# A change to a kernel

A Trainium2 kernel in Tile for eight cores. Each change is traced through the code before it is run; then its result is given, and at the end why.

## The reference

~~~python
import numpy as np
import jax
import jax.numpy as jnp
def _softmax(x, axis=-1):
    return jax.nn.softmax(x, axis=axis)
def _gelu(x):
    return jax.nn.gelu(x, approximate=True)
def _silu(x):
    return jax.nn.silu(x)
def _sigmoid(x):
    return jax.nn.sigmoid(x)
def _layernorm(x, axis=-1, eps=1e-05):
    m = jnp.mean(x, axis=axis, keepdims=True)
    v = jnp.var(x, axis=axis, keepdims=True)
    return (x - m) / jnp.sqrt(v + eps)
def _scatter_add(tgt, idx, src, axis=0):
    return tgt.at[idx].add(src)
def _segment_sum(src, seg, n):
    return jax.ops.segment_sum(src, seg, n)
kernel_name = 'mk_macaron_d1_jaxref_r8_5de910'
def setup_float32(seed: int=0):
    np.random.seed(seed)
    _w = jnp.asarray
    def _L0_attn_setup():
        import jax, jax.numpy as jnp
        import numpy as np
        BATCH, SEQ, D_MODEL, STATE_DIM = (8, 256, 128, 128)
        def _cayley_circulant_eigenvalues(a_params, n):
            half_n = n // 2
            a_full = jnp.zeros((n,), dtype=a_params.dtype)
            a_full = a_full.at[1:half_n].set(a_params[:half_n - 1])
            a_full = a_full.at[half_n + 1:].set(-a_params[:half_n - 1][::-1])
            omega = jnp.fft.fft(a_full).imag
            w2 = omega * omega
            denom = 1.0 + w2
            return ((1.0 - w2) / denom + 1j * (-2.0 * omega / denom)).astype(jnp.complex64)
        key = jax.random.key(0)
        k1, k2, k3, k4 = jax.random.split(key, 4)
        u = jax.random.normal(k1, (BATCH, SEQ, D_MODEL), dtype=jnp.float32)
        a_params = jax.random.normal(k2, (STATE_DIM // 2,), dtype=jnp.float32) * 0.1
        B_w = jax.random.normal(k3, (STATE_DIM, D_MODEL), dtype=jnp.float32) / np.sqrt(D_MODEL).astype(np.float32)
        C_w = jax.random.normal(k4, (D_MODEL, STATE_DIM), dtype=jnp.float32) / np.sqrt(STATE_DIM).astype(np.float32)
        D = jnp.zeros((D_MODEL,), dtype=jnp.float32)
        return {'u': u, 'a_params': a_params, 'B_w': B_w, 'C_w': C_w, 'D': D}
    _L0_attn_in = _L0_attn_setup()
    def _L0_ffn_setup():
        import jax, jax.numpy as jnp
        import numpy as np
        B, S, D = (4, 256, 128)
        E = 8
        F = 512
        T = B * S
        CAP = 160
        key = jax.random.key(0)
        k1, k2, k3, k4 = jax.random.split(key, 4)
        inputs = jax.random.normal(k1, (B, S, D), dtype=jnp.float32)
        gate_w = jax.random.normal(k2, (D, E), dtype=jnp.float32) / np.sqrt(D)
        w1 = jax.random.normal(k3, (E, D, F), dtype=jnp.float32) / np.sqrt(D)
        w2 = jax.random.normal(k4, (E, F, D), dtype=jnp.float32) / np.sqrt(F)
        return {'inputs': inputs, 'gate_w': gate_w, 'w1': w1, 'w2': w2}
    _L0_ffn_in = _L0_ffn_setup()
    _d = {'L0_attn_u': _L0_attn_in['u'], 'L0_attn_a_params': _L0_attn_in['a_params'], 'L0_attn_B_w': _L0_attn_in['B_w'], 'L0_attn_C_w': _L0_attn_in['C_w'], 'L0_attn_D': _L0_attn_in['D'], 'L0_ffn_gate_w': _L0_ffn_in['gate_w'], 'L0_ffn_w1': _L0_ffn_in['w1'], 'L0_ffn_w2': _L0_ffn_in['w2']}
    _x0 = _d['L0_attn_u']
    _d['L0_attn_u'] = jax.random.normal(jax.random.fold_in(jax.random.key(0), 1), (8, 512, 128), dtype=_x0.dtype)
    del _x0
    return _d
def reference_float32(L0_attn_u, L0_attn_a_params, L0_attn_B_w, L0_attn_C_w, L0_attn_D, L0_ffn_gate_w, L0_ffn_w1, L0_ffn_w2):
    def _L0_attn_ref(u, a_params, B_w, C_w, D):
        import jax, jax.numpy as jnp
        import numpy as np
        BATCH, SEQ, D_MODEL, STATE_DIM = (8, 256, 128, 128)
        def _cayley_circulant_eigenvalues(a_params, n):
            half_n = n // 2
            a_full = jnp.zeros((n,), dtype=a_params.dtype)
            a_full = a_full.at[1:half_n].set(a_params[:half_n - 1])
            a_full = a_full.at[half_n + 1:].set(-a_params[:half_n - 1][::-1])
            omega = jnp.fft.fft(a_full).imag
            w2 = omega * omega
            denom = 1.0 + w2
            return ((1.0 - w2) / denom + 1j * (-2.0 * omega / denom)).astype(jnp.complex64)
        n = B_w.shape[0]
        lambdas = _cayley_circulant_eigenvalues(a_params, n)
        Bu = jnp.einsum('bsd,nd->bsn', u, B_w)
        def step(h, bu_t):
            Wh = jnp.fft.ifft(lambdas * jnp.fft.fft(h.astype(jnp.float32))).real.astype(h.dtype)
            h_new = Wh + bu_t
            return (h_new, h_new)
        h0 = jnp.zeros((u.shape[0], n), dtype=u.dtype)
        _, hs = jax.lax.scan(step, h0, jnp.swapaxes(Bu, 0, 1))
        y = jnp.einsum('sbn,dn->bsd', hs, C_w) + D * u
        return y
    def _L0_ffn_ref(inputs, gate_w, w1, w2):
        import jax, jax.numpy as jnp
        import numpy as np
        B, S, D = (4, 256, 128)
        E = 8
        F = 512
        T = B * S
        CAP = 160
        tokens = inputs.reshape(-1, D)
        logits = tokens @ gate_w
        probs = jax.nn.softmax(logits, axis=-1)
        expert_idx = jnp.argmax(probs, axis=-1)
        mask1 = jax.nn.one_hot(expert_idx, E, dtype=tokens.dtype)
        pos = (jnp.cumsum(mask1, axis=0) - 1.0).astype(jnp.int32)
        sec_mask = mask1[:, :, None] * jax.nn.one_hot(pos, CAP, dtype=tokens.dtype)
        combine_weights = probs[:, :, None] * sec_mask
        expert_input = jnp.einsum('tec,td->ecd', sec_mask, tokens)
        h = jax.nn.relu(jnp.einsum('ecd,edf->ecf', expert_input, w1))
        expert_output = jnp.einsum('ecf,efd->ecd', h, w2)
        out = jnp.einsum('tec,ecd->td', combine_weights, expert_output)
        return out.reshape(inputs.shape)
    x = L0_attn_u
    x = x + 0.5 * _L0_ffn_ref(_layernorm(x, axis=-1), L0_ffn_gate_w, L0_ffn_w1, L0_ffn_w2)
    x = x + _L0_attn_ref(_layernorm(x, axis=-1), L0_attn_a_params, L0_attn_B_w, L0_attn_C_w, L0_attn_D)
    x = x + 0.5 * _L0_ffn_ref(_layernorm(x, axis=-1), L0_ffn_gate_w, L0_ffn_w1, L0_ffn_w2)
    return x
_drawn_inputs = setup_float32
def setup_float32(seed=0):
    import zlib
    import numpy as np
    out = dict(_drawn_inputs(seed))
    spreads = {'L0_attn_D': (0.0, 0.8)}
    factors = {}
    for name, (base, spread) in spreads.items():
        noise = np.random.default_rng([zlib.crc32(name.encode()), seed]).standard_normal(out[name].shape)
        drawn = base * np.exp(spread * noise) if base else spread * noise
        out[name] = jnp.asarray(drawn.astype(out[name].dtype))
    for name, factor in factors.items():
        out[name] = (out[name] * factor).astype(out[name].dtype)
    return out
def setup_inputs():
    return {k: jnp.asarray(v).astype(jnp.bfloat16) for k, v in setup_float32(0).items()}
def reference(**inputs):
    out = reference_float32(**{k: v.astype(jnp.float32) for k, v in inputs.items()})
    return jax.tree.map(lambda v: v.astype(jnp.bfloat16), out)
~~~

## The kernel

This version passes the check below. Parts that the changes do not touch are left out, as marked.

~~~python
from contextlib import ExitStack
import ml_dtypes
import numpy as np
import concourse.bass as bass
from concourse import mybir
BF = mybir.dt.bfloat16
F32 = mybir.dt.float32
F16 = mybir.dt.float16
ALU = mybir.AluOpType
AF = mybir.ActivationFunctionType
AX = mybir.AxisListType
CAP = 160
NE = 8
STEP = CAP + 1
def input_shard_spec():
    m = ("core_a", "core_b", "hbm")
    return {
        "L0_attn_u": (m, None, None),
        "L0_ffn_w1": (m, None, None),
        "L0_ffn_w2": (m, None, None),
    }
def _consts():
    i = np.arange(128)
    ident = np.eye(128)
    cen = np.eye(128) - 1.0 / 128
    tri = (i[:, None] <= i[None, :]).astype(np.float64)
    a2 = tri - 1.0
    a2m = a2 + 8192.0 * ident
    identm = -float(STEP) * ident
    slot = np.repeat(np.arange(1, CAP + 1), 2)[None, :].repeat(128, 0)
    swap = np.zeros((128, 128))
    for j in range(64):
        swap[j + 64, j] = -1.0
        swap[j, j + 64] = 1.0
    bf = np.concatenate([ident, cen, a2m, slot, a2, tri, identm, swap], 1).astype(ml_dtypes.bfloat16)
    n = i[:, None]
    k = np.arange(64)[None, :]
    ang = 2 * np.pi * ((n * k) % 128) / 128
    qre = np.cos(ang)
    qim = -np.sin(ang)
    qim[:, 0] = 1.0 - 2.0 * (i % 2)
    q1 = np.concatenate([qre, qim], 1)
    q2 = np.concatenate([qim, -qre], 1)
    pre = 2.0 / 128 * np.cos(ang)
    pre[:, 0] = 1.0 / 128
    pim = -2.0 / 128 * np.sin(ang)
    pim[:, 0] = (1.0 - 2.0 * (i % 2)) / 128
    p1 = np.concatenate([pre, pim], 1)
    p2 = np.concatenate([pim, -pre], 1)
    ssin = np.zeros((128, 128))
    nn = np.arange(1, 64)[:, None]
    s = -2.0 * np.sin(2 * np.pi * ((nn * k) % 128) / 128)
    ssin[0:63, :] = np.concatenate([s, s], 1)
    gs = np.zeros((128, 10))
    for e in range(8):
        gs[:, e] = -STEP * (8 - e) + i + 1
    for g in range(2):
        gs[:, 8 + g] = -STEP * (8 - i // 16) + 129 + 16 * g + i % 16
    w8 = np.tile(8.0 - np.arange(8), 4)[None, :].repeat(128, 0)
    fa = np.concatenate([ssin, gs, w8], 1).astype(np.float32)
    fq = np.concatenate([q1, q2, p1, p2], 1).astype(np.float32)
    pt = np.zeros((8, 128, 16), np.float32)
    for r in range(8):
        pt[r, :, 0] = 8 - r
        pt[r, :, 8:16] = (np.arange(8) < r).astype(np.float32)[None, :]
    return bf, fa, fq, pt
class K:
    pass
class Bank:
    def __init__(self):
        self.tile = None
        self.left = 0
        self.first = True
    def f32(self):
        return self.tile[:]
    def bf(self):
        return self.tile[:].bitcast(BF)
class Plan:
    HOP = 0.18
    SAME = {"V": 0.13, "A": 0.14, "G": 0.1, "P": 0.0, "S": 0.0}
    def __init__(self, avail):
        self.ops = []
        self.avail = dict(avail)
        self.writers, self.readers = {}, {}
    def op(self, eng, dur, fn, r=(), w=(), acc=(), lat=0.0):
        o = K()
        o.eng, o.fn, o.lat = eng, fn, lat
        o.dur = dur if isinstance(dur, dict) else {e: dur for e in eng}
        o.i = len(self.ops)
        o.deps, o.at = set(), 0.0
        for t in tuple(r):
            assert t in self.writers or t in self.avail, t
            o.deps |= set(self.writers.get(t, ()))
            o.at = max(o.at, self.avail.get(t, 0.0))
        for t in w:
            o.deps |= set(self.writers.get(t, ())) | set(self.readers.get(t, ()))
        for t in r:
            self.readers.setdefault(t, []).append(o.i)
        for t in w:
            self.writers.setdefault(t, []).append(o.i)
        for t in acc:
            self.writers.setdefault(t, []).append(o.i)
        o.banks = [t for t in {*r, *w, *acc} if isinstance(t, Bank)]
        for b in o.banks:
            b.left += 1
        self.ops.append(o)
    def run(self, t0, tiles, filler):
        ops = self.ops
        n = len(ops)
        succ = [[] for _ in ops]
        for o in ops:
            for d in o.deps:
                succ[d].append(o.i)
        rank = [0.0] * n
        for o in reversed(ops):
            tail = max((rank[k] for k in succ[o.i]), default=0.0)
            rank[o.i] = min(o.dur.values()) + o.lat + self.HOP + tail
        free = {e: t0 for e in "VAGPS"}
        banks = [(t0, t) for t in tiles]
        done = {}
        where = {}
        todo = set(range(n))
        waiting = {o.i: len(o.deps) for o in ops}
        ready = {i for i in todo if not waiting[i]}
        last_pe = t0
        while todo:
            best = None
            for i in ready:
                o = ops[i]
                fresh = [b for b in o.banks if b.tile is None]
                if len(fresh) > len(banks):
                    continue
                at = o.at
                if fresh:
                    at = max(at, sorted(t for t, _ in banks)[len(fresh) - 1] + self.HOP)
                for e in o.eng:
                    t = max(free[e], at)
                    for d in o.deps:
                        t = max(t, done[d] + (self.SAME[e] if where[d] == e and not ops[d].lat else self.HOP))
                    key = (t - 0.06 * 0, -rank[i], o.dur[e])
                    fin = t + o.dur[e]
                    if len(o.eng) > 1:
                        key = (t, -rank[i], fin)
                    if best is None or key < best[0]:
                        best = (key, i, e, t)
            assert best is not None, "out of banks"
            _, i, e, t = best
            o = ops[i]
            for b in o.banks:
                if b.tile is None:
                    banks.sort(key=lambda q: q[0])
                    b.tile = banks.pop(0)[1]
            if e == "P":
                filler(t - last_pe)
                last_pe = t + o.dur[e]
            o.fn(e)
            free[e] = t + o.dur[e]
            done[i] = t + o.dur[e] + o.lat
            where[i] = e
            for b in o.banks:
                b.left -= 1
                if not b.left:
                    banks.append((done[i], b.tile))
            todo.discard(i)
            ready.discard(i)
            for k in succ[i]:
                waiting[k] -= 1
                if not waiting[k]:
                    ready.add(k)
def kernel(tc, ins, outs):
    nc = tc.nc
    V, A, G, PE = nc.vector, nc.scalar, nc.gpsimd, nc.tensor
    bfc, fac, fqc, pt = _consts()
    d_bf = nc.inline_tensor(bfc, name="c_bf")
    d_fa = nc.inline_tensor(fac, name="c_fa")
    d_fq = nc.inline_tensor(fqc, name="c_fq")
    d_pt = nc.inline_tensor(pt, name="c_pt")
    out = outs[0]
    with ExitStack() as es:
        pool = es.enter_context(tc.sbuf_pool(name="sb", bufs=1))
        pp = es.enter_context(tc.psum_pool(name="ps", bufs=1))
        def T(shape, dt, name):
            return pool.tile(shape, dt, name=name)
        bank_tiles = [pp.tile([128, 512], F32, name=f"bank{k}") for k in range(8)]
        pfill = bank_tiles.pop()
        B = {}
        for s in (0, 1):
            B["m", s] = T([128, 8, 4], BF, f"mall{s}")
            B["c", s] = T([128, 8, 8], BF, f"call{s}")
            B["ya", s] = T([128, 8, 128], BF, f"ya{s}")
            B["yb", s] = T([128, 2, 128], BF, f"yb{s}")
        B["x", 0] = T([128, 8, 512], BF, "xall0")
        for c in range(4):
            B["x", 1, c] = T([128, 8, 128], BF, f"xall1{c}")
        fin = T([128, 8, 512], BF, "fin")
        cc = es.enter_context(
            tc.collective(
                replica_groups=[list(range(8))],
                shared_outs=[t[:] for t in B.values()] + [fin[:]],
                sems=11,
            )
        )
        es.enter_context(tc.manual_schedule())
        x0 = T([128, 4, 128], BF, "x0")
        cb = T([128, bfc.shape[1]], BF, "cb")
        fa = T([128, fac.shape[1]], F32, "fa")
        gate = T([128, 8], BF, "gate")
        ap_ = T([64, 1], BF, "ap_")
        ptt = T([128, 16], F32, "ptt")
        NB = 384 + 2 * CAP
        nc.sync.dma_start(out=x0[:], in_=ins["L0_attn_u"][0, :, :].rearrange("(c p) f -> p c f", c=4))
        nc.scalar.dma_start(out=cb[:, 0:256], in_=d_bf[:, 0:256])
        nc.scalar.dma_start(out=gate[:], in_=ins["L0_ffn_gate_w"][:, :])
        nc.scalar.dma_start(out=fa[:], in_=d_fa[:, :])
        nc.scalar.dma_start(out=ap_[:], in_=ins["L0_attn_a_params"][:].rearrange("(p a) -> p a", a=1))
        A.preload_act_table_set("natural_log_exp_and_others")
        nc.sync.dma_start(out=cb[:, 256:NB], in_=d_bf[:, 256:NB])
        pid = nc.sync.partition_id()
        nc.sync.dma_start(out=ptt[:].unsqueeze(1), in_=d_pt[bass.ds(pid, 1), :, :].rearrange("a p f -> p a f"))
        w1r = T([128, 512], BF, "w1r")
        w2 = T([128, 4, 128], BF, "w2")
        bw = T([128, 128], BF, "bw")
        cw = T([128, 128], BF, "cw")
        dv = T([128, 1], BF, "dv")
        fq = T([128, 512], F32, "fq")
        ident, cen, a2m = (cb[:, 128 * q:128 * q + 128] for q in range(3))
        slot = cb[:, 384:NB].rearrange("p (s b) -> p s b", b=2)
        slot1 = slot[:, :, 0]
        a2, tri, identm, swap = (cb[:, NB + 128 * q:NB + 128 * q + 128] for q in range(4))
        ssin = fa[:, 0:128]
        gs = fa[:, 128:138]
        w8 = fa[:, 138:170].rearrange("p (c e) -> p c e", c=4)
        q12, p1, p2 = fq[:, 0:256], fq[:, 256:384], fq[:, 384:512]
        eid8 = ptt[:, 0:1]
        ones = T([128, 128], BF, "ones")
        V.memset(ones[:], 1.0)
        dum = T([128, 512], BF, "dum")
        V.memset(dum[:], 0.0)
        eps = T([128, 1], F32, "eps")
        V.memset(eps[:], 1e-5)
        one = T([128, 1], F32, "one")
        V.memset(one[:], 1.0)
        zero32 = T([128, 32], F32, "zero32")
        V.memset(zero32[:], 0.0)
        E = T([128, 2, 130], F32, "E")
        V.memset(E[:, 0, 0:1], 1.0)
        V.memset(E[:, 1, 0:1], 0.0)
        prefb = T([128, 8], BF, "prefb")
        def fill(n):
            for _ in range(n):
                PE.matmul(pfill[:], lhsT=dum[:, 0:128], rhs=dum[:], start=True, stop=True)
        R = Plan({"x0": 2.8, "cb1": 2.8, "gate": 2.9, "fa": 3.4, "ap": 3.8, "cb2": 3.4, "ptt": 4.0, "const": 0.5})
        E_ = {"V": V, "A": A, "G": G, "P": PE}
        def v(dur, fn, r=(), w=()):
            R.op("V", dur, lambda e: fn(), r, w)
        def a(dur, fn, r=(), w=()):
            R.op("A", dur, lambda e: fn(), r, w)
        def g(dur, fn, r=(), w=(), lat=0.0):
            R.op("G", dur, lambda e: fn(), r, w, lat=lat)
        def p(dur, fn, r=(), w=(), acc=()):
            R.op("P", dur, lambda e: fn(), r, w, acc)
        def copy(da, dv_, out_, src, r, w):
            R.op("AV", {"A": da, "V": dv_},
                 lambda e: A.copy(out_, src()) if e == "A" else V.tensor_copy(out_, src()), r, w)
        def mm(o, l, r, start=True, stop=True):
            PE.matmul(o, lhsT=l, rhs=r, start=start, stop=stop)
        def send(dur_lat, sem, dst, src, r, w, pat="R p f -> S p R f", **kw):
            def fn():
                inc = cc.remote_dma_broadcast_einops(dst, src, remote_sem=cc.sems[sem], repeat=pat, **kw)
                cc.wait_inc(cc.sems[sem], inc, acquire=[dst])
            g(0.12, fn, r, w, lat=dur_lat)
        ghi = T([128, 8], BF, "ghi")
        glo = T([128, 8], BF, "glo")
        pg = Bank()
        p(0.02, lambda: mm(pg.f32()[:, 0:8], cen, gate[:]), ["cb1", "gate"], [pg])
        v(0.07, lambda: V.tensor_copy(ghi[:], pg.f32()[:, 0:8]), [pg], ["ghi"])
        v(0.08, lambda: V.tensor_tensor(glo[:], pg.f32()[:, 0:8], ghi[:], op=ALU.subtract), [pg, "ghi"], ["glo"])
        v(0.07, lambda: V.tensor_copy(prefb[:], ptt[:, 8:16]), ["ptt"], ["prefb"])
        def late(name, key, dst, src):
            g(0.05, lambda: G.memset(key, 0.0), ["sent0"], ["g" + name])
            R.op("S", 0.42, lambda e: nc.sync.dma_start(out=dst, in_=src), ["g" + name], [name], lat=1.9)
        om = T([128, 6], F32, "om")
        apf = T([64, 1], F32, "apf")
        pom = Bank()
        v(0.07, lambda: V.tensor_copy(apf[:], ap_[:]), ["ap"], ["apf"])
        p(0.1, lambda: mm(pom.f32()[:, 0:1], ssin[0:64, :], apf[:]), ["fa", "apf"], [pom])
        v(0.07, lambda: V.tensor_copy(om[:, 0:1], pom.f32()[:, 0:1]), [pom], ["om0"])
        v(0.07, lambda: V.tensor_tensor(om[:, 1:2], om[:, 0:1], om[:, 0:1], op=ALU.mult), ["om0"], ["om1"])
        v(0.07, lambda: V.tensor_scalar(om[:, 2:3], om[:, 1:2], 1.0, None, op0=ALU.add), ["om1"], ["om2"])
        v(0.07, lambda: V.tensor_scalar(om[:, 4:5], om[:, 1:2], -1.0, 1.0, op0=ALU.mult, op1=ALU.add), ["om1"], ["om4"])
        v(0.08, lambda: V.reciprocal(om[:, 3:4], om[:, 2:3]), ["om2"], ["om3"])
# ... lines 292 to 294 left out
        def table_level(k):
# ... lines 296 to 299 left out
            if k < 5:
                d = 0.13 + 0.001 * w
                v(d, lambda: V.tensor_scalar(t1[:], E[:, :, 1:1 + w], cm, None, op0=ALU.mult), prev, [f"et{k}"])
                v(d, lambda: V.scalar_tensor_tensor(E[:, 0, w + 1:w + 1 + w], E[:, 1, 1:1 + w], sm, t1[:, 0, :],
                                                    op0=ALU.mult, op1=ALU.subtract, reverse1=True),
# ... lines 305 to 329 left out
                def lg(c=c):
                    o = M.pl.f32()[:, 8 * c:8 * c + 8]
                    mm(o, M.tok(c), ghi[:], True, False)
                    mm(o, M.tok(c), glo[:], False, True)
# ... lines 334 to 342 left out
            v(0.1, lambda: V.tensor_tensor(eqw[:], eq[:], w8, op=ALU.mult), [f"eq{s}", "fa"], [f"eqw{s}"])
# ... lines 344 to 346 left out
            def count():
                with nc.allow_low_precision("small exact counts"):
                    V.tensor_reduce(cnt[:], mask[:].rearrange("p c e -> p e c"), axis=AX.X, op=ALU.add)
# ... lines 350 to 353 left out
            def pvf():
                for c in range(4):
                    mm(pv.f32()[:, 128 * c:128 * c + 128], M.fin_tok(c), cen)
# ... lines 357 to 360 left out
                def pwf():
                    for c in range(4):
                        o = pw.f32()[:, 8 * c:8 * c + 8]
                        mm(o, M.fin_tok(c), ghi[:], True, False)
                        mm(o, M.fin_tok(c), glo[:], False, True)
# ... lines 366 to 389 left out
        def expert(M, sizes, na, ng):
# ... lines 391 to 405 left out
            def own_pos():
                mm(po3(), a2, M.mask[:], True, False)
                for c in range(4):
                    mm(po3()[:, c:, :], ones[:], M.mask[:, c, :].unsqueeze(1).to_broadcast([128, 4 - c, 8]), False, False)
                for r in range(7):
                    mm(po3(), prefb[:, r:r + 1].to_broadcast([128, 128]), b4(B["c", s][:, r, :]), False, r == 6)
            p(0.4, own_pos, [f"mask{s}", f"call{s}", "cb3", "prefb"], [po])
            t8 = T([128, 4, 8], BF, f"t8{s}")
            gr = T([128, 4], BF, f"gr{s}")
            v(0.11, lambda: V.scalar_tensor_tensor(t8[:], po3(), float(STEP), M.mask[:], op0=ALU.min, op1=ALU.mult),
              [po, f"mask{s}"], [f"t8{s}"])
            def red():
                with nc.allow_low_precision("exact integers"):
                    V.tensor_reduce(gr[:], t8[:], axis=AX.X, op=ALU.add)
            v(0.1, red, [f"t8{s}"], [f"gr{s}"])
            pb = Bank()
            def pbf():
                for c in range(4):
                    o = pb.f32()[:, 128 * c:128 * c + 128]
                    mm(o, M.me[:, c:c + 1].to_broadcast([128, 128]), identm, True, False)
                    mm(o, gr[:, c:c + 1].to_broadcast([128, 128]), ident, False, True)
            p(0.53, pbf, [f"gr{s}", f"me{s}", "cb3"], [pb])
            gb = T([128, 512], F16, f"gb{s}")
            a(0.48, lambda: A.copy(gb[:], pb.f32()), [pb], [f"gb{s}"])
            st = M.st = [T([128, 512], BF, f"st{s}_{k}") for k in range(10)]
            for k in range(10):
                v(0.263, lambda k=k: V.tensor_scalar(st[k][:], gb[:], gs[:, k:k + 1], None, op0=ALU.is_equal),
                  [f"gb{s}", "fa"], [f"st{s}{k}"])
            px = Bank()
            q = [0]
            def gather(t, g0, n, key, span):
                def fn():
                    for jj in span:
                        j = 2 * g0 + jj
                        mm(px.f32()[:, 0:CAP], M.chunk(j // 4, j % 4), t[:, jj // 2, :, jj % 2], q[0] == 0, q[0] == 31)
                        q[0] += 1
                p(0.083 * len(span), fn, [key, f"xall{s}"], [], [px])
            g0 = 0
            for i, n in enumerate(sizes):
                t = T([128, n, CAP, 2], BF, f"oh{s}_{i}")
                v(0.065 + 0.168 * n, lambda t=t, g0=g0, n=n: V.tensor_tensor(
                    t[:], slot.unsqueeze(1).to_broadcast([128, n, CAP, 2]),
                    sl[:, g0:g0 + n, :].unsqueeze(2).to_broadcast([128, n, CAP, 2]), op=ALU.is_equal),
                  [f"sl{s}", "cb2"], [f"oh{s}{i}"])
                gather(t, g0, n, f"oh{s}{i}", range(2 * n))
                g0 += n
            for i in range(na):
                t = T([128, 1, CAP, 2], BF, f"oha{s}_{i}")
                d2 = T([128, 1, CAP, 2], BF, f"d2{s}_{i}")
                for j in range(2):
                    a(0.32, lambda j=j, d2=d2, g0=g0: A.activation(d2[:, 0, :, j], slot1, AF.Square, scale=-1.0,
                                                                  bias=sl[:, g0, j:j + 1]),
                      [f"sl{s}", "cb2"], [f"d2{s}{i}{j}"])
# ... lines 459 to 477 left out
            for half in range(2):
                ph = Bank()
                def hf(half=half, ph=ph):
                    for b in range(2):
                        mm(ph.f32()[:, b * CAP:(b + 1) * CAP], w1c[:, :, 2 * half + b], xe[:])
                def relu(e, half=half, ph=ph):
                    src = ph.f32()[:, 0:2 * CAP].rearrange("p (b s) -> p b s", b=2)
                    if e == "A":
                        A.activation(h[:, 2 * half:2 * half + 2, :], src, AF.Relu)
                    else:
                        V.tensor_scalar(h[:, 2 * half:2 * half + 2, :], src, 0.0, None, op0=ALU.max)
                p(0.17, hf, [f"xe{s}", "w1c"], [ph])
                R.op("AV", {"A": 0.32, "V": 0.4}, relu, [ph], [f"h{s}{half}"])
            y1 = T([128, 128], BF, f"y1{s}")
            y2 = T([32, 128], BF, f"y2{s}")
            py, py2 = Bank(), Bank()
            for half in range(2):
                def yf(half=half):
                    for f in (2 * half, 2 * half + 1):
                        mm(py.f32()[:, 0:128], h[:, f, 0:128], w2[:, f, :], f == 0, f == 3)
                p(0.13, yf, [f"h{s}{half}", "w2"], [py])
            for half in range(2):
                def yf2(half=half):
                    for f in (2 * half, 2 * half + 1):
                        mm(py2.f32()[0:32, 0:128], h[:, f, 128:160], w2[:, f, :], f == 0, f == 3)
                p(0.13, yf2, [f"h{s}{half}", "w2"], [py2])
            copy(0.16, 0.2, y1[:], lambda: py.f32()[:, 0:128], [py], [f"y1{s}"])
            copy(0.16, 0.2, y2[:], lambda: py2.f32()[0:32, 0:128], [py2], [f"y2{s}"])
            send(1.55, 4 * s + 3, B["ya", s][:], y1[:], [f"y1{s}"], [f"ya{s}", f"yo{s}"])
            send(1.4, 9 + s, B["yb", s][:], y2[:], [f"y2{s}", f"yo{s}"], [f"yb{s}"], pat="R (g p) f -> S (R p) g f",
                 sizes={"p": 16})
        def combine(M, c, pc):
            s = M.s
            def fn():
                for k in range(10):
                    rhs = B["ya", s][:, k, :] if k < 8 else B["yb", s][:, k - 8, :]
                    mm(pc.f32()[:, 0:128], M.st_tok(k, c), rhs, k == 0, k == 9)
            p(0.66, fn, [f"st{s}{k}" for k in range(10)] + [f"ya{s}", f"yb{s}"], [pc])
        M0 = K()
        M0.s, M0.fresh = 0, False
        send(3.4, 0, B["x", 0][:], x0[:].rearrange("p c d -> p (c d)"), ["x0"], ["xall0"])
        xT0 = T([128, 4, 128], BF, "xT0")
        M0.tok = M0.fin_tok = lambda c: xT0[:, c, :]
        M0.tokk = M0.fin_tokk = lambda c: f"xT0{c // 2}"
        M0.chunk = lambda r, c: B["x", 0][:, r, 128 * c:128 * c + 128]
        M0.st_tok = lambda k, c: M0.st[k][:, 128 * c:128 * c + 128]
        M0.pl = Bank()
        for half in range(2):
            q = Bank()
            def tf(half=half, q=q):
                for c in range(2):
                    PE.transpose(q.bf()[:, 128 * c:128 * c + 128], x0[:, 2 * half + c, :], ident)
            p(0.22, tf, ["x0", "cb1"], [q])
            copy(0.26, 0.2, xT0[:, 2 * half:2 * half + 2, :],
                 lambda q=q: q.bf()[:, 0:256].rearrange("p (c n) -> p c n", c=2), [q], [f"xT0{half}"])
        route(M0)
        late("cb3", cb[0:1, NB:NB + 1], cb[:, NB:], d_bf[:, NB:])
        late("w1r", w1r[0:1, 0:1], w1r[:], ins["L0_ffn_w1"][0, :, :])
        late("bw", bw[0:1, 0:1], bw[:], ins["L0_attn_B_w"][:, :])
        late("dv", dv[0:1, :], dv[:], ins["L0_attn_D"][:].rearrange("(p a) -> p a", a=1))
        late("cw", cw[0:1, 0:1], cw[:], ins["L0_attn_C_w"][:, :])
        late("fq", fq[0:1, 0:1], fq[:], d_fq[:, :])
        late("w2", w2[0:1, 0, 0:1], w2[:], ins["L0_ffn_w2"][0, :, :].rearrange("(p a) d -> p a d", a=4))
        w1c = T([128, 128, 4], BF, "w1c")
        pw1 = Bank()
        p(0.27, lambda: mm(pw1.f32(), cen, w1r[:]), ["w1r", "cb1"], [pw1])
        copy(0.48, 0.6, w1c[:].rearrange("p b a -> p (b a)"), lambda: pw1.f32(), [pw1], ["w1c"])
        a(0.31, lambda: A.copy(tabT[:], E[:, :, 0:128]), [f"E{x}{k}" for x in "cs" for k in range(8)], ["tabT"])
        pt_ = Bank()
        def ttf():
            for h in range(2):
                PE.transpose(pt_.bf()[:, 128 * h:128 * h + 128], tabT[:, h, :], ident)
        p(0.13, ttf, ["tabT"], [pt_])
        copy(0.26, 0.25, tab[:], lambda: pt_.bf()[:, 0:256], [pt_], ["tab"])
        a(0.3, lambda: A.activation(r1[:], ident, AF.Copy, scale=E[:, 0, 128:129]), ["Ec7"], ["r1"])
        v(0.26, lambda: V.scalar_tensor_tensor(rot[:], swap, E[:, 1, 128:129], r1[:], op0=ALU.mult, op1=ALU.add),
          ["Es7", "r1", "cb3"], ["rot"])
        bsum = T([128, 1], F32, "bsum")
        bcp = T([128, 128], F32, "bcp")
# ... lines 557 to 574 left out
        def m12f():
            mm(pn.f32()[:, 0:128], p1, cwT[:])
            mm(pn.f32()[:, 128:256], p2, cwT[:])
# ... lines 578 to 580 left out
        x1 = [T([128, 128], BF, f"x1_{c}") for c in range(4)]
        x2 = [T([128, 128], BF, f"x2_{c}") for c in range(4)]
# ... lines 583 to 597 left out
        pr = [T([128, 256], BF, f"prod{c}") for c in range(4)]
# ... lines 599 to 604 left out
        def block(c):
            pc, q, pv, pG, py, q2 = (Bank() for _ in range(6))
            combine(M0, c, pc)
            v(0.27, lambda: V.scalar_tensor_tensor(x1[c][:], pc.f32()[:, 0:128], M0.w[:, c:c + 1], x0[:, c, :],
                                                   op0=ALU.mult, op1=ALU.add), [pc, "w0", "x0"], [f"x1{c}"])
            v(0.2, lambda: V.bn_stats(stt[:, c, :], x1[c][:]), [f"x1{c}"], [f"bn{c}"])
            v(0.08, lambda: V.bn_aggr(mv[:, c, :], stt[:, c, :]), [f"bn{c}"], [f"mv{c}"])
            a(0.19, lambda: A.activation(rs[:, c:c + 1], mv[:, c, 1:2], AF.Ln, bias=eps[:]), [f"mv{c}"], [f"ln{c}"])
            a(0.1, lambda: A.activation(rs[:, c:c + 1], rs[:, c:c + 1], AF.Exp, scale=-0.5), [f"ln{c}"], [f"rss{c}"])
            p(0.07, lambda: PE.transpose(q.bf()[:, 0:128], x1[c][:], ident), [f"x1{c}"], [q])
            copy(0.16, 0.13, xTs[c][:], lambda: q.bf()[:, 0:128], [q], [f"xTs{c}"])
            p(0.2, lambda: mm(pv.f32()[:, 0:384], xTs[c][:], vrhs[:]), [f"xTs{c}", "vrhs"], [pv])
            v(0.4, lambda: V.scalar_tensor_tensor(pr[c][:], pv.f32()[:, 0:256], rs[:, c:c + 1], tab[:],
                                                  op0=ALU.mult, op1=ALU.mult), [pv, f"rss{c}", "tab"], [f"pr{c}"])
            a(0.25, lambda: A.activation(pdc[c][:], pv.f32()[:, 256:384], AF.Copy, scale=rs[:, c:c + 1]),
              [pv, f"rss{c}"], [f"pdc{c}"])
            def trif():
                for h in range(2):
                    mm(pG.f32()[:, 0:128], pr[c][:, 128 * h:128 * h + 128], tri, h == 0, h == 1)
            p(0.13, trif, [f"pr{c}", "cb3"], [], [pG])
            if c:
                p(0.1, lambda: mm(pG.f32()[:, 128:129], rot[:], gl[:, c - 1:c]), [f"gl{c - 1}", "rot"], [], [pG])
                v(0.07, lambda: V.tensor_copy(car[:, c:c + 1], pG.f32()[:, 128:129]), [pG], [f"car{c}"])
            if c < 3:
                v(0.07, lambda: V.tensor_tensor(gl[:, c:c + 1], pG.f32()[:, 127:128], car[:, c:c + 1], op=ALU.add),
                  [pG] + ([f"car{c}"] if c else ["const"]), [f"gl{c}"])
            v(0.4, lambda: V.scalar_tensor_tensor(
                hh[c][:], pG.f32()[:, 0:128].unsqueeze(1).to_broadcast([128, 2, 128]), car[:, c:c + 1], tabT[:],
                op0=ALU.add, op1=ALU.mult), [pG, "tabT"] + ([f"car{c}"] if c else ["const"]), [f"hh{c}"])
            p(0.07, lambda: mm(py.f32()[:, 0:128], ident, x1[c][:], True, False), [f"x1{c}"], [py])
            p(0.07, lambda: mm(py.f32()[:, 0:128], ident, pdc[c][:], False, False), [f"pdc{c}"], [py])
            def yf():
                for h in range(2):
                    mm(py.f32()[:, 0:128], hh[c][:, h, :], m12[:, h, :], False, h == 1)
            p(0.13, yf, [f"hh{c}", "m12"], [py])
            copy(0.16, 0.2, x2[c][:], lambda: py.f32()[:, 0:128], [py], [f"x2{c}"])
            def bx():
                incs.append(cc.remote_dma_broadcast_einops(
                    B["x", 1, c][:], x2[c][:], remote_sem=cc.sems[4], repeat="R p f -> S p R f"))
                if len(incs) == 4:
                    cc.wait_inc(cc.sems[4], sum(incs), acquire=[B["x", 1, k][:] for k in range(4)])
            R.op("G", 0.12, lambda e: bx(), [f"x2{c}"], ["xall1"], lat=1.6)
            p(0.07, lambda: PE.transpose(q2.bf()[:, 0:128], x2[c][:], ident), [f"x2{c}"], [q2])
            copy(0.16, 0.13, xT1[:, 128 * c:128 * c + 128], lambda: q2.bf()[:, 0:128], [q2], [f"xT1{c}"])
        for c in range(4):
            block(c)
        route(M1)
        pxf = Bank()
        xf = T([128, 4, 128], BF, "xf")
        def xff():
            for c in range(4):
                mm(pxf.f32()[:, 128 * c:128 * c + 128], M1.fin_tok(c), ident)
        p(0.27, xff, [f"xT1{c}" for c in range(4)], [pxf])
        copy(0.48, 0.6, xf[:].rearrange("p c d -> p (c d)"), lambda: pxf.f32(), [pxf], ["xf"])
        expert(M1, (1, 2, 3, 3, 2, 2), 2, 1)
        x3 = T([128, 4, 128], BF, "x3")
        for c in range(4):
            pc = Bank()
            combine(M1, c, pc)
            v(0.27, lambda c=c, pc=pc: V.scalar_tensor_tensor(
                x3[:, c, :], pc.f32()[:, 0:128], M1.w[:, c:c + 1], xf[:, c, :], op0=ALU.mult, op1=ALU.add),
              [pc, "w1", "xf"], [f"x3{c}"])
        send(3.4, 8, fin[:], x3[:].rearrange("p c d -> p (c d)"), [f"x3{c}" for c in range(4)], ["fin"])
        R.op("S", 0.4, lambda e: nc.sync.dma_start(out=out.rearrange("r (p c) f -> p r (c f)", c=4), in_=fin[:]),
             ["fin"], ["out"], lat=5.0)
        fill(4)
        R.run(2.8, bank_tiles, lambda gap: fill(int((gap - 0.1) / 0.3)) if gap > 0.4 else None)
~~~

## The check

Each version is built for the chip and then run in the instruction-level simulator with its race detector on. The run must end, and the outputs must be finite and agree with the reference within bounds. A version can fail by a data race, a semaphore race, a deadlock, NaN or inf, wrong values, a read of memory that it has not written, or a refusal by the build. The simulator fills memory that was never written with NaN and refuses most reads of bytes that still belong to an earlier tile. Tile gives a tile its slot at its first write; tiles of one tag take their slots in the order in which the code first writes them, while other ready work may be reordered; a deadlock over slots is found when the kernel is built.

## Change 1, to the kernel above

~~~diff
--- before.py
+++ after.py
@@ -32,7 +32,6 @@
     for j in range(64):
         swap[j + 64, j] = -1.0
         swap[j, j + 64] = 1.0
-    bf = np.concatenate([ident, cen, a2m, slot, a2, tri, identm, swap], 1).astype(ml_dtypes.bfloat16)
     n = i[:, None]
     k = np.arange(64)[None, :]
     ang = 2 * np.pi * ((n * k) % 128) / 128
@@ -57,13 +56,16 @@
     for g in range(2):
         gs[:, 8 + g] = -STEP * (8 - i // 16) + 129 + 16 * g + i % 16
     w8 = np.tile(8.0 - np.arange(8), 4)[None, :].repeat(128, 0)
-    fa = np.concatenate([ssin, gs, w8], 1).astype(np.float32)
+    pt = np.zeros((8, 16))
+    for r in range(8):
+        pt[r, 0] = 8 - r
+        pt[r, 8:16] = np.arange(8) < r
+    pt = pt.reshape(1, 128).repeat(128, 0)
+    fa = np.concatenate([ssin, gs, w8, pt], 1).astype(np.float32).view(ml_dtypes.bfloat16)
+    b16 = lambda *x: np.concatenate(x, 1).astype(ml_dtypes.bfloat16)
+    bf = np.concatenate([b16(ident, cen, a2m, slot), fa, b16(a2, tri, identm, swap)], 1)
     fq = np.concatenate([q1, q2, p1, p2], 1).astype(np.float32)
-    pt = np.zeros((8, 128, 16), np.float32)
-    for r in range(8):
-        pt[r, :, 0] = 8 - r
-        pt[r, :, 8:16] = (np.arange(8) < r).astype(np.float32)[None, :]
-    return bf, fa, fq, pt
+    return bf, fq
 class K:
     pass
 class Bank:
@@ -76,7 +78,8 @@
     def bf(self):
         return self.tile[:].bitcast(BF)
 class Plan:
-    HOP = 0.18
+    HOP = 0.19
+    LOOK = 0.12
     SAME = {"V": 0.13, "A": 0.14, "G": 0.1, "P": 0.0, "S": 0.0}
     def __init__(self, avail):
         self.ops = []
@@ -124,7 +127,7 @@
         ready = {i for i in todo if not waiting[i]}
         last_pe = t0
         while todo:
-            best = None
+            cand = []
             for i in ready:
                 o = ops[i]
                 fresh = [b for b in o.banks if b.tile is None]
@@ -133,18 +136,17 @@
                 at = o.at
                 if fresh:
                     at = max(at, sorted(t for t, _ in banks)[len(fresh) - 1] + self.HOP)
+                opts = []
                 for e in o.eng:
                     t = max(free[e], at)
                     for d in o.deps:
                         t = max(t, done[d] + (self.SAME[e] if where[d] == e and not ops[d].lat else self.HOP))
-                    key = (t - 0.06 * 0, -rank[i], o.dur[e])
-                    fin = t + o.dur[e]
-                    if len(o.eng) > 1:
-                        key = (t, -rank[i], fin)
-                    if best is None or key < best[0]:
-                        best = (key, i, e, t)
-            assert best is not None, "out of banks"
-            _, i, e, t = best
+                    opts.append((t + o.dur[e], t, e))
+                _, t, e = min(opts)
+                cand.append((t, -rank[i], i, e))
+            assert cand, "out of banks"
+            t, _, i, e = min(cand)
+            _, t, i = min((r_, t_, i_) for t_, r_, i_, e_ in cand if e_ == e and t_ <= t + self.LOOK)
             o = ops[i]
             for b in o.banks:
                 if b.tile is None:
@@ -170,11 +172,9 @@
 def kernel(tc, ins, outs):
     nc = tc.nc
     V, A, G, PE = nc.vector, nc.scalar, nc.gpsimd, nc.tensor
-    bfc, fac, fqc, pt = _consts()
+    bfc, fqc = _consts()
     d_bf = nc.inline_tensor(bfc, name="c_bf")
-    d_fa = nc.inline_tensor(fac, name="c_fa")
     d_fq = nc.inline_tensor(fqc, name="c_fq")
-    d_pt = nc.inline_tensor(pt, name="c_pt")
     out = outs[0]
     with ExitStack() as es:
         pool = es.enter_context(tc.sbuf_pool(name="sb", bufs=1))
@@ -203,20 +203,18 @@
         es.enter_context(tc.manual_schedule())
         x0 = T([128, 4, 128], BF, "x0")
         cb = T([128, bfc.shape[1]], BF, "cb")
-        fa = T([128, fac.shape[1]], F32, "fa")
         gate = T([128, 8], BF, "gate")
         ap_ = T([64, 1], BF, "ap_")
         ptt = T([128, 16], F32, "ptt")
-        NB = 384 + 2 * CAP
+        NA = 384 + 2 * CAP
+        NB = NA + 2 * 298
+        pid = V.partition_id()
         nc.sync.dma_start(out=x0[:], in_=ins["L0_attn_u"][0, :, :].rearrange("(c p) f -> p c f", c=4))
         nc.scalar.dma_start(out=cb[:, 0:256], in_=d_bf[:, 0:256])
         nc.scalar.dma_start(out=gate[:], in_=ins["L0_ffn_gate_w"][:, :])
-        nc.scalar.dma_start(out=fa[:], in_=d_fa[:, :])
         nc.scalar.dma_start(out=ap_[:], in_=ins["L0_attn_a_params"][:].rearrange("(p a) -> p a", a=1))
         A.preload_act_table_set("natural_log_exp_and_others")
         nc.sync.dma_start(out=cb[:, 256:NB], in_=d_bf[:, 256:NB])
-        pid = nc.sync.partition_id()
-        nc.sync.dma_start(out=ptt[:].unsqueeze(1), in_=d_pt[bass.ds(pid, 1), :, :].rearrange("a p f -> p a f"))
         w1r = T([128, 512], BF, "w1r")
         w2 = T([128, 4, 128], BF, "w2")
         bw = T([128, 128], BF, "bw")
@@ -224,9 +222,10 @@
         dv = T([128, 1], BF, "dv")
         fq = T([128, 512], F32, "fq")
         ident, cen, a2m = (cb[:, 128 * q:128 * q + 128] for q in range(3))
-        slot = cb[:, 384:NB].rearrange("p (s b) -> p s b", b=2)
+        slot = cb[:, 384:NA].rearrange("p (s b) -> p s b", b=2)
         slot1 = slot[:, :, 0]
         a2, tri, identm, swap = (cb[:, NB + 128 * q:NB + 128 * q + 128] for q in range(4))
+        fa = cb[:, NA:NB].bitcast(F32)
         ssin = fa[:, 0:128]
         gs = fa[:, 128:138]
         w8 = fa[:, 138:170].rearrange("p (c e) -> p c e", c=4)
@@ -235,7 +234,7 @@
         ones = T([128, 128], BF, "ones")
         V.memset(ones[:], 1.0)
         dum = T([128, 512], BF, "dum")
-        V.memset(dum[:], 0.0)
+        G.memset(dum[:], 0.0)
         eps = T([128, 1], F32, "eps")
         V.memset(eps[:], 1e-5)
         one = T([128, 1], F32, "one")
@@ -246,10 +245,10 @@
         V.memset(E[:, 0, 0:1], 1.0)
         V.memset(E[:, 1, 0:1], 0.0)
         prefb = T([128, 8], BF, "prefb")
-        def fill(n):
+        def fill(n, w=256):
             for _ in range(n):
-                PE.matmul(pfill[:], lhsT=dum[:, 0:128], rhs=dum[:], start=True, stop=True)
-        R = Plan({"x0": 2.8, "cb1": 2.8, "gate": 2.9, "fa": 3.4, "ap": 3.8, "cb2": 3.4, "ptt": 4.0, "const": 0.5})
+                PE.matmul(pfill[:, 0:w], lhsT=dum[:, 0:128], rhs=dum[:, 0:w], start=True, stop=True)
+        R = Plan({"x0": 2.8, "cb1": 2.8, "gate": 2.7, "fa": 3.4, "ap": 3.4, "cb2": 3.4, "const": 0.5})
         E_ = {"V": V, "A": A, "G": G, "P": PE}
         def v(dur, fn, r=(), w=()):
             R.op("V", dur, lambda e: fn(), r, w)
@@ -275,6 +274,7 @@
         p(0.02, lambda: mm(pg.f32()[:, 0:8], cen, gate[:]), ["cb1", "gate"], [pg])
         v(0.07, lambda: V.tensor_copy(ghi[:], pg.f32()[:, 0:8]), [pg], ["ghi"])
         v(0.08, lambda: V.tensor_tensor(glo[:], pg.f32()[:, 0:8], ghi[:], op=ALU.subtract), [pg, "ghi"], ["glo"])
+        v(0.07, lambda: V.tensor_copy(ptt[:], fa[:, bass.ds(pid * 16 + 170, 16)]), ["fa"], ["ptt"])
         v(0.07, lambda: V.tensor_copy(prefb[:], ptt[:, 8:16]), ["ptt"], ["prefb"])
         def late(name, key, dst, src):
             g(0.05, lambda: G.memset(key, 0.0), ["sent0"], ["g" + name])
@@ -428,9 +428,15 @@
             gb = T([128, 512], F16, f"gb{s}")
             a(0.48, lambda: A.copy(gb[:], pb.f32()), [pb], [f"gb{s}"])
             st = M.st = [T([128, 512], BF, f"st{s}_{k}") for k in range(10)]
+            std = T([128, 512], BF, f"std{s}")
+            def stf(e, k):
+                if e == "V":
+                    V.tensor_scalar(st[k][:], gb[:], gs[:, k:k + 1], None, op0=ALU.is_equal)
+                else:
+                    A.activation(std[:], gb[:], AF.Square, scale=-1.0, bias=gs[:, k:k + 1])
+                    A.activation(st[k][:], std[:], AF.Relu, scale=-1.0, bias=one[:])
             for k in range(10):
-                v(0.263, lambda k=k: V.tensor_scalar(st[k][:], gb[:], gs[:, k:k + 1], None, op0=ALU.is_equal),
-                  [f"gb{s}", "fa"], [f"st{s}{k}"])
+                R.op("AV", {"A": 1.1, "V": 0.263}, lambda e, k=k: stf(e, k), [f"gb{s}", "fa"], [f"st{s}{k}"])
             px = Bank()
             q = [0]
             def gather(t, g0, n, key, span):
@@ -503,8 +509,8 @@
                 p(0.13, yf2, [f"h{s}{half}", "w2"], [py2])
             copy(0.16, 0.2, y1[:], lambda: py.f32()[:, 0:128], [py], [f"y1{s}"])
             copy(0.16, 0.2, y2[:], lambda: py2.f32()[0:32, 0:128], [py2], [f"y2{s}"])
-            send(1.55, 4 * s + 3, B["ya", s][:], y1[:], [f"y1{s}"], [f"ya{s}", f"yo{s}"])
-            send(1.4, 9 + s, B["yb", s][:], y2[:], [f"y2{s}", f"yo{s}"], [f"yb{s}"], pat="R (g p) f -> S (R p) g f",
+            send(1.3, 4 * s + 3, B["ya", s][:], y1[:], [f"y1{s}"], [f"ya{s}", f"yo{s}"])
+            send(1.2, 9 + s, B["yb", s][:], y2[:], [f"y2{s}", f"yo{s}"], [f"yb{s}"], pat="R (g p) f -> S (R p) g f",
                  sizes={"p": 16})
         def combine(M, c, pc):
             s = M.s
@@ -621,7 +627,7 @@
             def trif():
                 for h in range(2):
                     mm(pG.f32()[:, 0:128], pr[c][:, 128 * h:128 * h + 128], tri, h == 0, h == 1)
-            p(0.13, trif, [f"pr{c}", "cb3"], [], [pG])
+            p(0.13, trif, [f"pr{c}", "cb3"], [f"tri{c}"], [pG])
             if c:
                 p(0.1, lambda: mm(pG.f32()[:, 128:129], rot[:], gl[:, c - 1:c]), [f"gl{c - 1}", "rot"], [], [pG])
                 v(0.07, lambda: V.tensor_copy(car[:, c:c + 1], pG.f32()[:, 128:129]), [pG], [f"car{c}"])
@@ -631,7 +637,7 @@
             v(0.4, lambda: V.scalar_tensor_tensor(
                 hh[c][:], pG.f32()[:, 0:128].unsqueeze(1).to_broadcast([128, 2, 128]), car[:, c:c + 1], tabT[:],
                 op0=ALU.add, op1=ALU.mult), [pG, "tabT"] + ([f"car{c}"] if c else ["const"]), [f"hh{c}"])
-            p(0.07, lambda: mm(py.f32()[:, 0:128], ident, x1[c][:], True, False), [f"x1{c}"], [py])
+            p(0.07, lambda: mm(py.f32()[:, 0:128], ident, x1[c][:], True, False), [f"x1{c}", f"tri{c}"], [py])
             p(0.07, lambda: mm(py.f32()[:, 0:128], ident, pdc[c][:], False, False), [f"pdc{c}"], [py])
             def yf():
                 for h in range(2):
@@ -643,7 +649,7 @@
                     B["x", 1, c][:], x2[c][:], remote_sem=cc.sems[4], repeat="R p f -> S p R f"))
                 if len(incs) == 4:
                     cc.wait_inc(cc.sems[4], sum(incs), acquire=[B["x", 1, k][:] for k in range(4)])
-            R.op("G", 0.12, lambda e: bx(), [f"x2{c}"], ["xall1"], lat=1.6)
+            R.op("G", 0.12, lambda e: bx(), [f"x2{c}"], acc=["xall1"], lat=1.6)
             p(0.07, lambda: PE.transpose(q2.bf()[:, 0:128], x2[c][:], ident), [f"x2{c}"], [q2])
             copy(0.16, 0.13, xT1[:, 128 * c:128 * c + 128], lambda: q2.bf()[:, 0:128], [q2], [f"xT1{c}"])
         for c in range(4):
@@ -667,5 +673,5 @@
         send(3.4, 8, fin[:], x3[:].rearrange("p c d -> p (c d)"), [f"x3{c}" for c in range(4)], ["fin"])
         R.op("S", 0.4, lambda e: nc.sync.dma_start(out=out.rearrange("r (p c) f -> p r (c f)", c=4), in_=fin[:]),
              ["fin"], ["out"], lat=5.0)
-        fill(4)
-        R.run(2.8, bank_tiles, lambda gap: fill(int((gap - 0.1) / 0.3)) if gap > 0.4 else None)
+        fill(5, 512)
+        R.run(2.8, bank_tiles, lambda gap: fill(int((gap - 0.25) / 0.14)) if gap > 0.4 else None)
~~~

### Trace

1. Hunks in order.
 - `_consts`: `pt` becomes [128, 128] and joins `fa`; `fa` is viewed as bf16 and placed inside `bf`; two arrays are returned instead of four.
 - `Plan`: `HOP` 0.19, a new `LOOK`, and a new rule for choosing the next op.
 - `kernel`: tile `fa` and two DMAs go; `NA`, `NB`, `pid = V.partition_id()` and `fa = cb[:, NA:NB].bitcast(F32)` come in.
 - `dum` is set by `G`; `fill` takes a width; the avail table loses `ptt`; `ptt` is written by a Vector copy.
 - `expert`: tile `std` and a ScalarE way to build `st[k]`.
 - Send latencies change in the plan only.
 - `block`: token `tri{c}`; the `bx` op uses `acc=["xall1"]`.
 - The closing `fill` calls change.

2. Constant layout. `ident, cen, a2m` take 384 columns and `slot` takes 320, so `NA` = 704. `fa` has 128 + 10 + 32 + 128 = 298 floats, which are 596 bf16 columns, so `NB` = 704 + 596 = 1300, equal to `NA + 2 * 298`. Then come `a2, tri, identm, swap`, ending at 1812. The concatenation of bf16 arrays copies bits, and `.view` acts on a contiguous float32 array, so no value is rounded. Byte offset of `NA` is 1408, a multiple of 4; `gs` starts 512 bytes later and `w8` at float 138. Fp32 alignment holds if the tile base is aligned, and slots are padded to a multiple of 32 bytes per partition.

3. Could low halves of floats look like bf16 NaN and matter? Only a DMA moves them as bf16. Every compute reader shown goes through `fa`, a float32 view: `ssin`, `gs`, `w8`, and the `ptt` copy. The integer tables have zero low halves, and only the sine table has arbitrary ones. A plain copy computes nothing, so no NaN arises from it.

4. Who writes `fa` before its first read? `nc.sync.dma_start(out=cb[:, 256:NB], in_=d_bf[:, 256:NB])` covers columns 256 to 1299, which include 704 to 1299, and it is issued before any planned op. The late load writes `cb[:, NB:]`, after a memset of `cb[0:1, NB:NB + 1]`, and overlaps neither. `slot` stops at `NA`.

5. The table row. Row r of the old table held 8 − r in column 0 and `arange(8) < r` in columns 8 to 15. The new flat table holds the same at 16r. `bass.ds(pid * 16 + 170, 16)` gives 170 to 185 for core 0, 234 to 249 for core 4, and 282 to 297 for core 7, inside 298. The register comes from `V.partition_id()` and the user is `V.tensor_copy`, so the register and the instruction are on one engine. Source and destination are both float32 in SBUF, and a register-held start is element aligned.

6. Does every reader of `ptt` find a writer? The op that writes `["ptt"]` stands directly before the `prefb` op in plan order, so the assertion in `Plan.op` finds a writer there and for later readers, which then depend on it. The left-out part of `expert` presumably reads `eid8`; its tokens are not visible.

7. `dum` by GpSimd: a bf16 SBUF memset is legal there, and the fill matmuls read it afterwards under Tile's tracking. `pfill[:, 0:w]` with `w` 256 or 512 stays within one 2 KiB bank, and that bank was popped from the pool, so no planned op shares it. Data read with w = 512 is the whole of `dum`.

8. New ScalarE path. `gb` holds −161·weight plus a position, integers within about 1288, exact in fp16. The first activation gives (gs − gb)², rounded to bf16: zero stays 0 and any nonzero integer square stays at least 1. The second gives Relu(1 − that): exactly 1 on a match, otherwise 0. This equals `is_equal`. `bias=gs[:, k:k + 1]` and `bias=one[:]` are [128, 1] float32. `Square` and `Relu` were already in use with this table set. Large squares are around 1.7 million, finite in bf16.

9. Is the single `std` tile raced on? Each `stf` on ScalarE writes `std` and then reads it, and a second k overwrites it. All these accesses are on ACT, whose queue the Trainium skill calls strict FIFO, and Tile adds the waits for write-then-read and read-then-overwrite on a tile in program order. `st[k]` itself has one writer in either branch.

10. Scheduler. `opts` picks the engine that finishes soonest; `cand` holds at most one entry per ready op; the second `min` keeps the same engine `e_ == e` and start within 0.12, then takes the highest rank. The `t` unpacked belongs to the chosen `i`. Only ops whose deps are all emitted are in `ready`, so emission stays topological. A bank is returned to `banks` only when its last user was emitted, so two live `Bank` objects never share a tile. The same program runs on all cores, so no cross-core order differs.

11. Can `assert cand` fire for lack of banks? There are 7 tiles. A block holds `pc`, `q`, `pv`, `q2` briefly and `pG`, `py` longer. With `py` waiting on `tri{c}`, a held `py` always has its `pG` already placed. The rotation matmul for c needs `gl{c-1}`, hence the previous `pG`. An unfavourable case would be several `py` held while `m12` still needs `pn`; m12's inputs are ready early and its rank is high. The exact schedule cannot be formed with left-out ops, so this remains a residual risk rather than a finding.

12. `pG` flags. `trif` uses start on its first matmul and accumulates on the second inside one op. The rotation writes column 128 with start, before or after `trif`. Clearing touches bits and not data, and nothing later accumulates in that bank, so either order is right. `car` and `gl` read after both writers, since both are in `writers` when they are planned.

13. `bx` with `acc`. Formerly each `bx` waited on the earlier one; now they are unordered in the plan. `incs.append` and `len(incs) == 4` count in emission order, so the wait with `sum(incs)` comes after the fourth send, whichever block it is. The destinations `B["x", 1, c]` are distinct tiles. Readers of `"xall1"` come later in the plan and depend on all four ops, so none is emitted before the wait. Semaphore 4 has no other user: the `ya` sends use 3 and 7, `yb` 9 and 10, `fin` 8, and the first send 0. Sem numbers in left-out code are not visible, but the change adds none.

14. Removed waits: the two DMAs took with them only their own completions. Space falls by the two former pieces and rises by `std`, 1 KiB per partition and instance, which is small.

15. Weighing: no certain fault appears. The riskiest new access is the register-offset read of `fa`, closed by `NB = NA + 2 * 298` and the 298 upper bound for core 7. The remaining doubt is bank exhaustion at build under the new choice rule, or a builder refusal of the dynamic slice. The forecast is a pass.

Verdict before the run: it passes the check (chance of passing: 80 in 100).

### Result

The version produced NaN or inf.

~~~text
concourse.bass_interp.WorkerFailure: Worker process crashed during simulation: 1 (exit code 1), 2 (exit code 1), 3 (exit code 1), 4 (exit code 1), 5 (exit code 1), 6 (exit code 1)
Worker 1 raised bass_rust.NonfiniteError: c_bf has 128 nan elements, 0.09578544061302681%
(The other workers' errors are in this exception's `raised`, and on stderr.)
~~~

## Trying a fix

The message says that `c_bf` has 128 nan elements, 0.0957854% of those read. That makes 133632 elements, or 128 rows of 1044 columns: exactly `d_bf[:, 256:NB]` with `NB` = 1300. That DMA reads the float32 block `fa` as bf16 halves. The low half of a float is arbitrary; the sines of `ssin` likely supply all 128 patterns that decode as NaN. Step 3 took a moving DMA to be harmless, but its source is checked in its declared type. The `.view(ml_dtypes.bfloat16)` and the merged load set this off. A repair can move the words as float32. That type suits both parts: a packed bf16 pair has a finite bf16 as its high half, so the word is finite. The early, middle and late loads share the tensor, so all three change.

~~~diff
--- before.py
+++ after.py
@@ -64,5 +64,5 @@
     fa = np.concatenate([ssin, gs, w8, pt], 1).astype(np.float32).view(ml_dtypes.bfloat16)
     b16 = lambda *x: np.concatenate(x, 1).astype(ml_dtypes.bfloat16)
-    bf = np.concatenate([b16(ident, cen, a2m, slot), fa, b16(a2, tri, identm, swap)], 1)
+    bf = np.concatenate([b16(ident, cen, a2m, slot), fa, b16(a2, tri, identm, swap)], 1).view(np.float32)
     fq = np.concatenate([q1, q2, p1, p2], 1).astype(np.float32)
     return bf, fq
@@ -203,5 +203,5 @@
         es.enter_context(tc.manual_schedule())
         x0 = T([128, 4, 128], BF, "x0")
-        cb = T([128, bfc.shape[1]], BF, "cb")
+        cb = T([128, 2 * bfc.shape[1]], BF, "cb")
         gate = T([128, 8], BF, "gate")
         ap_ = T([64, 1], BF, "ap_")
@@ -211,9 +211,9 @@
         pid = V.partition_id()
         nc.sync.dma_start(out=x0[:], in_=ins["L0_attn_u"][0, :, :].rearrange("(c p) f -> p c f", c=4))
-        nc.scalar.dma_start(out=cb[:, 0:256], in_=d_bf[:, 0:256])
+        nc.scalar.dma_start(out=cb[:, 0:256].bitcast(F32), in_=d_bf[:, 0:128])
         nc.scalar.dma_start(out=gate[:], in_=ins["L0_ffn_gate_w"][:, :])
         nc.scalar.dma_start(out=ap_[:], in_=ins["L0_attn_a_params"][:].rearrange("(p a) -> p a", a=1))
         A.preload_act_table_set("natural_log_exp_and_others")
-        nc.sync.dma_start(out=cb[:, 256:NB], in_=d_bf[:, 256:NB])
+        nc.sync.dma_start(out=cb[:, 256:NB].bitcast(F32), in_=d_bf[:, 128:NB // 2])
         w1r = T([128, 512], BF, "w1r")
         w2 = T([128, 4, 128], BF, "w2")
@@ -538,5 +538,5 @@
                  lambda q=q: q.bf()[:, 0:256].rearrange("p (c n) -> p c n", c=2), [q], [f"xT0{half}"])
         route(M0)
-        late("cb3", cb[0:1, NB:NB + 1], cb[:, NB:], d_bf[:, NB:])
+        late("cb3", cb[0:1, NB:NB + 1], cb[:, NB:].bitcast(F32), d_bf[:, NB // 2:])
         late("w1r", w1r[0:1, 0:1], w1r[:], ins["L0_ffn_w1"][0, :, :])
         late("bw", bw[0:1, 0:1], bw[:], ins["L0_attn_B_w"][:, :])
~~~

The inline tensor becomes 128 by 906 float32 words, all finite, and the loads cover words 0 to 128, 128 to 650 and 650 to 906. They write the same bytes of `cb` as before, at even bf16 columns, and its width stays 1812, so space is unchanged. Many words of packed pairs are subnormal, but a copy without a cast keeps bits. Remaining risks are a bitcast DMA destination and later faults the first one hid, such as the register-offset read of `fa`. Chance of passing: 85 in 100.

The patched version passed the check.

The run confirms that float32 loads pass, and with them the bitcast DMA destination and the register-offset read of `fa`; no hunk was tested alone, and the patched version was not run on a chip. The patch only quiets the check: the same bytes reach the same addresses of `cb` in the same order, and compute reads them through the same views. It gives up no part of the change. No other printed table needs it.

## Why change 1 failed

The deciding rule is read from the message, whose element count matches the middle load, and from the patch that passed: a nonfinite element in a DMA source, judged in the dtype of the view through which it is read, stops the run, even if nothing computes with it in that dtype. Before the change `fa` had its own float32 inline tensor and tile, so its halves were never judged.

On a chip only the checker objects: the Trainium skill gives the plain DMA as a memory copy, and there is no cast here.

The trace in hindsight. Step 3 asked the right question and closed it wrongly: "Only a DMA moves them as bf16 ... A plain copy computes nothing, so no NaN arises from it." A pattern that already is a bf16 NaN counts as soon as the DMA reads it.

The step had itself noted that only the sine table has arbitrary low halves, and a count over it would have settled the matter. The magnitude of sin(13π/64) has the float32 low half 0x7FC0, a bf16 NaN. It occurs for 32 odd n with 2 values of k each, and `[s, s]` doubles that to 128. The step's claim that the integer tables have zero low halves is false for `gs`, whose integers of up to 11 bits spill up to three bits into the low half, though never into a NaN pattern.

Step 14 also miscounts. Only `fa` leaves (170 floats, 680 bytes per partition); `ptt` stays. `cb` grows by 596 columns, 1192 bytes, so this part rises by 512 bytes instead of falling. The space still fits.

The bank doubt of step 11 did not come about: the patched version keeps the same scheduler.

To carry over. When float32 constants are packed into a bf16 array by a bit view, check whether any low half has a bf16 exponent of all ones, since the simulator judges a DMA's source in the dtype of the view through which it is read. Packing under the wider dtype leaves the bytes alone and avoids the false NaN.
